# A change to a kernel

A Trainium2 kernel in raw Bass. Each change is traced through the code before it is run; then its result is given, and at the end why.

## The inputs

From the reference program:

~~~python
kernel_name = 'mk_adaln_attn_ffn_d1_seqx_r4_40bc87'
~~~

The reference program's inputs, by name, type and shape:

~~~text
x: float32 [64, 64, 1024]
cond_128: float32 [64, 128]
fside_S_0: float32 [64]
L0_cond_W0: float32 [128, 128]
L0_cond_b0: float32 [128]
L0_cond_W1: float32 [128, 128]
L0_cond_b1: float32 [128]
L0_cond_W2: float32 [128, 8]
L0_cond_b2: float32 [8]
L0_cond_weight: float32 [8, 64, 64, 1]
L0_cond_bias_k: float32 [8, 64]
L0_attn_Wq: float32 [1024, 32, 32]
L0_attn_bq: float32 [32, 32]
L0_attn_Wk: float32 [1024, 32, 1]
L0_attn_bk: float32 [32, 1]
L0_attn_Wv: float32 [1024, 32, 1]
L0_attn_bv: float32 [32, 1]
L0_cond2_weight: float32 [64, 16, 9]
L0_cond2_c_weight: float32 [64, 128]
L0_ffn_packed_weight: uint8 [512, 1024]
L0_ffn_scale: float32 []
L0_ffn_zero_point: float32 []
L0_ffn_bias: float32 [1024]
~~~

## The kernel

This version passes the check below. Parts that the changes do not touch are left out, as marked.

~~~python
import concourse.bass as bass
from concourse import mybir
from contextlib import ExitStack
F32 = mybir.dt.float32
F32R = mybir.dt.float32r
I32 = mybir.dt.int32
U8 = mybir.dt.uint8
U16 = mybir.dt.uint16
ALU = mybir.AluOpType
ACT = mybir.ActivationFunctionType
AX = mybir.AxisListType
P = 128
B, S, D = 64, 64, 1024
DH, NH = 32, 32
KE = 8
R = D // P
G, CG = 4, 16
TAPS, PAD = 9, 4
UB = 4
TU = 2
UT = UB * S
TN = UB // TU
NU = B // UB
NT = NU * TU
SLOTS = 16
SLICES = P // KE
W3 = 3 * DH
MW = P + 1
HALF = D // 2
ZLIM = 1000.0
NXT = 3
NXN = 3
# ... lines 33 to 38 stand in the diff
    AT[_name] = slice(NCOLS, NCOLS + _n)
    NCOLS += _n
def block_program(nc, xt_in, xc_in, cols, mix_w, wq, wvk, conv_w, ctx_w, packed_t, xn_in, bias_in, out):
    ctx = ExitStack()
    with ctx:
        def sb(name, shape, dt=F32):
            return ctx.enter_context(nc.sbuf_tensor(name, shape, dt))
        def ps(name):
            return ctx.enter_context(nc.psum_tensor(name, [P, 512], F32))
        def sem(name):
            return ctx.enter_context(nc.semaphore(name))
        xt = sb("xt", [P, NXT, R, UT])
        xn = sb("xn", [P, NXN, TU, D])
        bias_n = sb("bias_n", [P, D])
        xc = sb("xc", [P, 2, UB, G, MW])
        o_c = sb("o_c", [P, 2, UB, G, DH])
        c_hi = sb("c_hi", [P, UB, G, MW], F32R)
        c_lo = sb("c_lo", [P, UB, G, MW], F32R)
        w3 = sb("w3", [P, R, W3])
        z_own = sb("z_own", [P, NZ - 4, TU, W3])
        qkv_bias = sb("qkv_bias", [P, TU, W3])
        top_own = sb("top_own", [P, 2, TU, DH])
        prob = sb("prob", [P, TU, DH, DH])
        num = sb("num", [P, TU, DH])
        qkv_sb = sb("qkv_sb", [P, 2, TU, W3])
        col_sb = sb("col_sb", [P, W3])
        k_max = sb("k_max", [P, TU])
        k_min = sb("k_min", [P, TU])
        top2 = sb("top2", [P, TU, DH])
# ... lines 68 to 74 stand in the diff
        w_ffn = sb("w_ffn", [P, R, D], F32R)
        cw = sb("cw", [P, 2, G, P])
        cw_hi = sb("cw_hi", [P, 2, G, P], F32R)
        cw_lo = sb("cw_lo", [P, 2, G, P], F32R)
        mix_t = sb("mix_t", [P, NT, 2, S])
        packed = sb("packed", [P, R, HALF], U8)
        low4 = sb("low4", [P, R, HALF], U8)
        rest_hi = sb("rest_hi", [P, P], F32R)
        rest_lo = sb("rest_lo", [P, P], F32R)
        ident = sb("ident", [P, P])
        ones = sb("ones", [P, P])
        cols_sb = sb("cols_sb", [P, NCOLS])
        cond_sb, w0_sb, w1_sb, w2_sb, b0_sb, b1_sb, cbias_sb, sc, zero, own, b2_all, mixb_all, brow_all = (
            cols_sb[:, at] for at in AT.values())
        b2_sb = b2_all[0:B, :]
        mixb_sb = mixb_all[0:KE, :]
        brow_sb = brow_all[0:NH, :]
        att = sb("att", [B, 2, KE])
        att_s = sb("att_s", [B, 3])
        mix_bias = sb("mix_bias", [P, NT])
        u_bias = sb("u_bias", [P, G, B])
        cbs = sb("cbs", [P, G])
        zp = sb("zp", [P, 5])
        zi = sb("zi", [P, 1], I32)
# ... lines 99 to 110 stand in the diff
        p_f = [ps("p_f0"), ps("p_f1")]
        p_conv = [ps("p_conv0"), ps("p_conv1")]
        p_ut = [ps("p_ut0"), ps("p_ut1")]
        p_sm = [ps("p_sm0"), ps("p_sm1")]
        p_mixed = p_ut + p_f
        def mixed_ps():
            return p_sm[0][:, 0:TU * W3].rearrange("p (t w) -> p t w", t=TU)
        def qkv(a):
            return qkv_sb[:, a % 2, :, :]
        def z_ps(a):
            return (p_f[1] if a in Z_EARLY else p_sm[1])[:, 0:TU * W3]
        def z_sb(a):
            return z_own[:, a % NZ, :, :] if a % NZ < NZ - 4 else z_late[:, a % NZ - NZ + 4, :, :]
# ... lines 124 to 139 stand in the diff
        s_ctx = sem("s_ctx")
        s_pk = sem("s_pk")
        s_x = [sem(f"s_xt{i}") for i in range(NXT)]
        s_xn = [sem(f"s_xn{i}") for i in range(NXN)]
        s_bias = sem("s_bias")
        s_xc = [sem(f"s_xcl{i}") for i in range(2)]
        s_out = [sem(f"s_out{i}") for i in range(NXN)]
        s_ow = sem("s_ow")
# ... lines 148 to 156 stand in the diff
        s_act0 = sem("s_act0")
        s_att = sem("s_att")
# ... lines 159 to 163 left out
        s_w3 = sem("s_w3")
# ... lines 165 to 167 left out
        s_cbs = sem("s_cbs")
# ... lines 169 to 173 left out
        s_ub = sem("s_ub")
# ... lines 175 to 178 left out
        s_qkv = sem("s_qkv")
# ... lines 180 to 188 left out
        s_o = sem("s_o")
        s_xo = sem("s_xo")
        s_xb = sem("s_xb")
        s_add = sem("s_add")
        s_edge = sem("s_edge")
        s_ch = sem("s_ch")
        s_cl = sem("s_cl")
        s_cl1 = sem("s_cl1")
# ... lines 197 to 201 left out
        s_f = sem("s_f")
        s_res = sem("s_res")
        block = ctx.enter_context(nc.Block())
# ... lines 205 to 207 left out
        def unit_of(p):
            return max(p - 1, 0)
# ... lines 210 to 221 stand in the diff
            n = batches(p)
            return v[:, unit_of(p) % 2, :, n[0] * S:n[-1] * S + S].rearrange("p r (n g c) -> p g n r c", n=len(n), g=G)[:, g, :, :, :]
        def weights(nibble, half):
            return w_ffn[:, :, 512 * half:512 * half + 512].rearrange("p r (q e) -> p r q e", e=2)[:, :, :, nibble]
# ... lines 226 to 241 stand in the diff
                eng.wait_ge(s_res, 2 * k + 2)
# ... lines 243 to 255 stand in the diff
                eng.dma_start(packed[:, :, :], packed_t).then_inc(s_pk, 16)
            def load_conv_weights():
# ... lines 258 to 299 stand in the diff
            load_x(8)
            load_c(3)
            save_o(3, 0)
            save_o(3, 1)
            spread_o(3)
            load_c(4)
# ... lines 306 to 308 left out
            save_o(4, 0)
# ... lines 310 to 316 left out
            for i in range(5, NU + 2):
                d = i - 2
                if i < NU:
                    save_o(i, 0)
                    save_o(i, 1)
                if i - 3 in Z_AT.values() and unit_at(i - 3) + 2 < NU:
                    load_x(unit_at(i - 3) + 2)
                if i < NU:
                    spread_o(i)
                store(TU * (d - 1) + 1)
                if i < NU - 1:
                    load_c(i + 1)
                if d < NU:
# ... lines 330 to 341 stand in the diff
            eng.wait_ge(s_ident, 1)
# ... lines 343 to 351 stand in the diff
            eng.wait_ge(s_zp, 2)
            eng.tensor_copy(zp[:, 2:3], zi[:, :]).then_inc(s_zp, 1)
            eng.wait_ge(s_zp, 3)
            eng.tensor_tensor(zp[:, 3:4], zp[:, 2:3], zero, ALU.subtract).then_inc(s_zp, 1)
            eng.tensor_scalar(zp[:, 4:5], zp[:, 2:3], -1.0, None, ALU.mult).then_inc(s_zp, 1)
            eng.wait_ge(s_zp, 4)
            rest = zp[:, 3:4].broadcast_to([P, P])
            eng.tensor_copy(rest_hi[:, :], rest).then_inc(s_rest, 1)
# ... lines 360 to 383 stand in the diff
                eng.tensor_tensor(rows_of(c_lo, p, g), rows_of(xc[:, unit_of(p) % 2, :, :, :], p, g),
                                  rows_of(c_hi, p, g).bitcast(F32), ALU.subtract).then_inc(s_cl, 1)
            def x_bias(k):
                u = k // TU
                if k % TU == 0 and u:
                    eng.wait_ge(s_add, added(u + 1, G - 1))
                eng.wait_ge(s_xn[u % NXN], 16 * (u // NXN + 1))
                if k == 0:
                    eng.wait_ge(s_bias, 16)
                x = xn[:, u % NXN, k % TU, :]
                eng.tensor_tensor(x, x, bias_n[:, :], ALU.add).then_inc(s_xb, 1)
            def x_o(k):
                u, t = k // TU, k % TU
                eng.wait_ge(s_xb, k + 1)
                eng.wait_ge(s_o, k + 1)
                runs = xn[:, u % NXN, t, :].rearrange("p (d e) -> p d e", d=DH)
                eng.tensor_tensor(runs, runs, o_val(k).unsqueeze(2).broadcast_to([P, DH, D // DH]), ALU.add).then_inc(s_xo, 1)
            def subtract(a, t):
                eng.wait_ge(s_score, TU * a + t + 1)
                eng.wait_ge(s_top, 5 * a + 5)
                eng.tensor_tensor(prob[:, t, :, :], prob[:, t, :, :], top(a)[:, t, :].unsqueeze(2).broadcast_to([P, DH, DH]), ALU.subtract).then_inc(s_subp, 1)
            def split_conv_weights():
                eng.wait_ge(s_cw, 16)
                eng.tensor_copy(cw_hi[:, :, :, :], cw[:, :, :, :]).then_inc(s_cwh, 1)
                eng.wait_ge(s_cwh, 1)
# ... lines 409 to 422 stand in the diff
            x_o(1)
            c_low(1, 2)
            add_o(2, 0)
            add_o(2, 1)
            c_low(1, 3)
            add_o(2, 2)
            add_o(2, 3)
            x_bias(2)
            x_bias(3)
# ... lines 432 to 473 left out
        def _(eng):
            eng.dma_start(mixw, mix_w).then_inc(s_mw, 16)
            for n, bias in enumerate((b0_sb, b1_sb)):
                eng.wait_ge(s_pe0, n + 1)
                eng.activation(h_sb[:, n, :], p_sm[0][:, 64 * n:64 * n + 64], ACT.Gelu, bias=bias).then_inc(s_act0, 1)
            eng.wait_ge(s_att, 2)
            eng.activation(att[:, 1, :], att[:, 0, :], ACT.Exp, scale=-1.0, bias=att_s[:, 0:1], accum_out=att_s[:, 1:2]).then_inc(s_act0, 1)
            eng.wait_ge(s_wvk, 16)
            eng.activation(w3[:, :, DH:W3], wvk_home, ACT.Copy).then_inc(s_w3vk, 1)
            for j in range(4):
# ... lines 484 to 486 left out
                for h in range(2):
                    rows = slice(h * S, h * S + S)
                    eng.activation(mix_t[rows, :, h, CG * j:CG * j + CG].rearrange("p t s -> p s t"),
                                   p_mixed[j][rows, :].rearrange("p (s t) -> p s t", t=NT), ACT.Copy).then_inc(s_mixt, 1)
            def convert_weights(half, part):
                eng.wait_ge(s_nib, half + 1)
                eng.wait_ge(s_zp, 5)
                eng.activation(weights(half, part), (low4, packed)[half][:, :, 256 * part:256 * part + 256], ACT.Identity, bias=zp[:, 4:5]).then_inc(s_wf, 1)
            def z_copy(a):
# ... lines 496 to 502 left out
                else:
                    eng.activation(z_sb(a).rearrange("p t w -> p (t w)"), z_ps(a), ACT.Copy).then_inc(s_zc, 1)
            def exp(a, t):
# ... lines 506 to 510 left out
                eng.activation(flat, flat, ACT.Exp, scale=float(DH) ** -0.5).then_inc(s_exp, 1)
            def c_high(p, g):
                eng.wait_ge(s_add, added(p, g))
                if p == TU and g == 0:
                    eng.wait_ge(s_edge, 2)
                if p >= TU:
                    eng.wait_ge(s_conv, G * (p - 1) + g + 1)
                eng.activation(rows_of(c_hi, p, g), rows_of(xc[:, unit_of(p) % 2, :, :, :], p, g), ACT.Copy).then_inc(s_ch, 1)
            def u_copy(p, g):
# ... lines 520 to 522 left out
                else:
                    eng.wait_ge(s_ub, G)
                for i, n in enumerate(batches(p)):
                    bat = UB * unit_of(p) + n
                    ins = eng.activation(u_sb[:, g % 2, i * P:(i + 1) * P], p_conv[g % 2][:, i * P:(i + 1) * P], ACT.Identity,
                                         bias=u_bias[:, g, bat:bat + 1], scale=sc)
                ins.then_inc(s_u, 1)
            def u_high(p, g):
                eng.wait_ge(s_ut, G * p + g + 1)
                b = unit_of(p)
                if b >= 2:
                    eng.wait_ge(s_f, 4 * (b - 1))
                eng.activation(ut_view(u_hi, p, g), columns(p_ut[g % 2], p).rearrange("p (n r c) -> p n r c", n=len(batches(p)), r=R), ACT.Copy).then_inc(s_uh, 1)
            def bias_of_u():
                eng.wait_ge(s_cb, 1)
# ... lines 538 to 551 stand in the diff
            exp(0, 0)
            z_copy(1)
# ... lines 554 to 573 left out
            z_copy(4)
            c_high(1, 3)
# ... lines 576 to 582 stand in the diff
            exp(2, 0)
            u_high(1, 1)
# ... lines 585 to 655 left out
        def _(eng):
            eng.wait_ge(s_small, 16)
            eng.wait_ge(s_pe0, 3)
            eng.scalar_tensor_tensor(out=att[:, 0, :], in0=p_sm[0][0:B, 128:128 + KE], scalar=-1.0, in1=b2_sb, op0=ALU.mult, op1=ALU.subtract).then_inc(s_att, 1)
# ... lines 660 to 664 left out
            eng.tensor_scalar(att_r[:, :, :], att[:, 1, :].unsqueeze(1).broadcast_to([B, SLICES, KE]), att_s[:, 2:3], None, ALU.mult).then_inc(s_att, 1)
# ... lines 666 to 675 stand in the diff
            eng.tensor_copy(bias3[:, :], p_sm[1][:, 0:W3]).then_inc(s_b3, 1)
            eng.wait_ge(s_pe0, 6)
# ... lines 678 to 690 stand in the diff
                return v.unsqueeze(1).broadcast_to([P, DH, DH])
            def bias_of_qkv(a):
                for t in range(TU):
                    eng.scalar_tensor_tensor(out=qkv_bias[:, t, :], in0=col_sb[:, :], scalar=mix_bias[:, TU * a + t:TU * a + t + 1],
                                             in1=bias3[:, :], op0=ALU.mult, op1=ALU.add).then_inc(s_qb, 1)
            def softmax_top(a):
# ... lines 697 to 700 left out
                eng.tensor_tensor(qkv(a), mixed_ps(), qkv_bias[:, :, :], ALU.add).then_inc(s_qkv, 1)
                q, k = qkv(a)[:, :, 0:DH], qkv(a)[:, :, 2 * DH:W3]
                eng.wait_ge(s_qkv, a + 1)
                for dst, op in ((k_max, ALU.max), (k_min, ALU.min)):
                    eng.tensor_reduce(dst[:, :], k, AX.X, op).then_inc(s_top, 1)
                for n, (dst, src) in enumerate(((top(a), k_max), (top2[:, :, :], k_min))):
                    eng.wait_ge(s_top, 5 * a + n + 1)
                    eng.tensor_tensor(dst, q, src[:, :].unsqueeze(2).broadcast_to([P, TU, DH]), ALU.mult).then_inc(s_top, 1)
                eng.wait_ge(s_top, 5 * a + 4)
                eng.tensor_tensor(top(a), top(a), top2[:, :, :], ALU.max).then_inc(s_top, 1)
            def score(a, t):
                if a:
                    eng.wait_ge(s_num, TU * (a - 1) + t + 1)
                eng.tensor_tensor(prob[:, t, :, :], down(qkv(a)[:, t, 0:DH]), along(qkv(a)[:, t, 2 * DH:W3]), ALU.mult).then_inc(s_score, 1)
            def subtract(a, t):
                eng.wait_ge(s_score, TU * a + t + 1)
                eng.wait_ge(s_top, 5 * a + 5)
                eng.tensor_tensor(prob[:, t, :, :], prob[:, t, :, :], down(top(a)[:, t, :]), ALU.subtract).then_inc(s_sub, 1)
            def sum_exp(a, t):
                eng.wait_ge(s_exp, TU * a + t + 1)
                eng.tensor_reduce(den[:, t, :], prob[:, t, :, :], AX.X, ALU.add).then_inc(s_den, 1)
            def times_v(a, t):
                eng.wait_ge(s_den, TU * a + t + 1)
                eng.tensor_tensor(prob[:, t, :, :], prob[:, t, :, :], along(qkv(a)[:, t, DH:2 * DH]), ALU.mult).then_inc(s_pv, 1)
            def sum_v(a, t):
                eng.wait_ge(s_pv, TU * a + t + 1)
                eng.tensor_reduce(num[:, t, :], prob[:, t, :, :], AX.X, ALU.add).then_inc(s_num, 1)
            def divide(a, t):
                k = TU * a + t
# ... lines 730 to 753 stand in the diff
            def c_low(p, g):
                eng.wait_ge(s_ch, G * p + g + 1)
                eng.wait_ge(s_conv, G * (p - 1) + g + 1)
                eng.tensor_tensor(rows_of(c_lo, p, g), rows_of(xc[:, unit_of(p) % 2, :, :, :], p, g),
                                  rows_of(c_hi, p, g).bitcast(F32), ALU.subtract).then_inc(s_cl1, 1)
            def turn_u(p, g):
# ... lines 760 to 767 stand in the diff
                eng.tensor_tensor(ut_view(u_lo, p, g), columns(p_ut[g % 2], p).rearrange("p (n r c) -> p n r c", n=len(batches(p)), r=R),
                                  ut_view(u_hi, p, g).bitcast(F32), ALU.subtract).then_inc(s_ul, 1)
            def finish(k, half):
                eng.wait_ge(s_f, 2 * k + half + 1)
# ... lines 772 to 779 stand in the diff
                sum_v(a, t)
                divide(a, t)
            def scores(a):
                softmax_top(a)
                for t in range(TU):
                    score(a, t)
                    subtract(a, t)
# ... lines 787 to 801 left out
            subtract(0, 0)
            score(0, 1)
            sum_exp(0, 0)
            times_v(0, 0)
# ... lines 806 to 831 stand in the diff
            divide(1, 0)
# ... lines 833 to 926 left out
            for i in range(5, NU + 2):
# ... lines 928 to 954 left out
                if b < NU:
                    turn_u(b + 1, 2)
                if a + 1 < NU:
                    subtract(a + 1, 0)
                if b < NU:
                    turn_u(b + 1, 3)
                    u_low(b + 1, 2)
                finish(TU * d + 1, 0)
# ... lines 963 to 968 stand in the diff
            def keep_busy(bank, n):
                for _ in range(n):
                    mm(bank[:, 0:P], ones[:, :], ones[:, :], start=True, stop=True)
            def project(a, t, half=None):
                if t == 0 and not half:
# ... lines 974 to 976 left out
                    elif a == 2:
# ... lines 978 to 980 left out
                for r in range(R) if half is None else range(4 * half, 4 * half + 4):
                    last = mm(z_ps(a)[:, t * W3:(t + 1) * W3], xt[:, a % NXT, r, t * P:(t + 1) * P], w3[:, r, :], start=(r == 0), stop=(r == R - 1))
                if t == TU - 1 and half != 0:
                    last.then_inc(s_z, 1)
            def mix(a):
# ... lines 986 to 993 stand in the diff
            def conv(p, g):
# ... lines 995 to 998 left out
                if p == TU and g < 2:
                    eng.wait_ge(s_cl1, g + 1)
# ... lines 1001 to 1003 left out
                for shift in range(2):
                    for w, src in ((cw_hi, c_hi), (cw_hi, c_lo), (cw_lo, c_hi)):
# ... lines 1006 to 1024 stand in the diff
                        eng.wait_ge(s_rest, 2)
                    eng.wait_ge(s_ul, G * (k + 1 if k < TU else k // TU + 2))
# ... lines 1027 to 1068 stand in the diff
            mm(p_sm[0][:, B:2 * B], w1_sb, h_sb[:, 0, :], start=True, stop=True).then_inc(s_pe0, 1)
            eng.wait_ge(s_act0, 2)
            mm(p_sm[0][0:B, 128:128 + KE], h_sb[:, 1, :], w2_sb, start=True, stop=True).then_inc(s_pe0, 1)
            eng.wait_ge(s_att, 4)
            eng.wait_ge(s_ident, 2)
            eng.transpose(p_sm[0][:, 192:192 + B], att_r[:, :, :].rearrange("b q k -> b (q k)"), ident[0:B, 0:B]).then_inc(s_pe0, 1)
            eng.wait_ge(s_ones, 1)
            mm(p_sm[1][:, 0:W3], ones[0:NH, :], brow_sb, start=True, stop=True).then_inc(s_pe0, 1)
            eng.wait_ge(s_att, 5)
            eng.wait_ge(s_mw, 16)
            for n in range(4):
                for j in range(4):
                    rows = slice(32 * j, 32 * j + 32)
                    for h in range(2):
                        last = mm(p_mixed[j][h * S:h * S + S, P * n:P * n + P].rearrange("p (s t) -> p s t", s=4), mixw[rows, n, :], att_t[rows, :, h::2],
                                  start=True, stop=True)
                    if n == 3:
                        last.then_inc(s_mixed, 1)
            mm(p_sm[0][:, 256:256 + B], mixb_sb, att_t[0:KE, 0, :], start=True, stop=True).then_inc(s_pe0, 1)
            eng.wait_ge(s_flag, 1)
            inexact = eng.value_load(flag[0:1, 0:1], min_val=0, max_val=1)
            keep_busy(p_conv[0], 7)
            eng.wait_ge(s_x[0], 16)
            eng.wait_ge(s_w3vk, 1)
# ... lines 1093 to 1099 stand in the diff
                for t in range(TU):
                    last = mm(p_conv[t][:, 0:W3], xt[:, 0, r, t * P:(t + 1) * P], w3[:, r, :], start=(r == 0), stop=(r == R - 1))
            last.then_inc(s_z, 1)
# ... lines 1103 to 1109 left out
            project(2, 0, 0)
            project(2, 0, 1)
# ... lines 1112 to 1133 stand in the diff
            project(4, 1, 0)
            project(4, 1, 1)
# ... lines 1136 to 1215 left out
            for d in range(3, NU):
# ... lines 1217 to 1234 left out
                if d + 1 < NU:
# ... lines 1236 to 1239 left out
                linear(TU * d + 1, 3)
                linear(TU * d + 1, 4)
# ... lines 1242 to 1247 stand in the diff
    from concourse.bass_utils import run_bass_kernel_spmd
    def arr(name):
        return np.asarray(inputs[name])
    x = arr("x")
    x_t = x.reshape(NU, UT, P, R).transpose(0, 2, 3, 1)
    x_pad = np.concatenate([np.zeros((B, S, PAD), np.float32), x, np.zeros((B, S, R - PAD), np.float32)], axis=2)
    x_c = x_pad.reshape(NU, UB, G, CG, MW, R).transpose(0, 5, 3, 1, 2, 4)
    taps = arr("L0_cond2_weight").reshape(G, CG, CG, TAPS).transpose(3, 2, 0, 1)
    conv_w = np.zeros((R, CG, 2, G, R, CG), np.float32)
# ... lines 1257 to 1261 left out
    mixb = np.zeros((P, P), np.float32)
    mixb[0:KE] = np.tile(arr("L0_cond_bias_k"), (1, 2))
    brow = np.zeros((P, W3), np.float32)
    brow[0:NH, 0:DH] = arr("L0_attn_bq").T
    brow[0, DH:2 * DH] = arr("L0_attn_bv").reshape(DH)
    brow[0, 2 * DH:] = arr("L0_attn_bk").reshape(DH)
    mix_w = arr("L0_cond_weight").reshape(KE, 4, 4, 4, S).transpose(1, 3, 0, 2, 4).reshape(P, 4, S)
    own = (np.arange(P)[:, None] // KE % 4 == np.arange(4)).astype(np.float32)
    def rows(v):
        return np.broadcast_to(v.reshape(1, -1), (P, v.size))
    small = {"cond": arr("cond_128").T, "w0": arr("L0_cond_W0"), "w1": arr("L0_cond_W1"), "w2": arr("L0_cond_W2"),
             "b0": arr("L0_cond_b0").reshape(P, 1), "b1": arr("L0_cond_b1").reshape(P, 1),
# ... lines 1274 to 1280 stand in the diff
        "mix_w": mix_w,
# ... lines 1282 to 1288 stand in the diff
    }
    nc = bacc.Bacc("TRN2", target_bir_lowering=False, num_devices=1, dynamic_dma_scratch_size=2048)
    args = {}
    for name, a in arrays.items():
        arrays[name] = a = np.ascontiguousarray(a)
        args[name] = nc.dram_tensor(name + "_in", a.shape, mybir.dt.from_np(a.dtype), kind="ExternalInput").ap()
    args["out"] = nc.dram_tensor("out_0", (NU, TU, P, D), F32, kind="ExternalOutput").ap()
    block_program(nc, **args)
    r = run_bass_kernel_spmd(nc, [{name + "_in": a for name, a in arrays.items()}], core_ids=[0])
    return r.results[0]["out_0"].reshape(B, S, D)
~~~

## The check

Each version is built for the chip and then run in the instruction-level simulator with its race detector on. The run must end, and the outputs must be finite and agree with the reference within bounds. A version can fail by a data race, a semaphore race, a deadlock, NaN or inf, wrong values, a read of memory that it has not written, or a refusal by the build. The simulator fills memory that was never written with NaN and refuses most reads of bytes that still belong to an earlier tile.

## Change 1, to the kernel above

~~~diff
--- before.py
+++ after.py
@@ -33,6 +33,8 @@
 NZ = 12
 NP = NU + 1
 Z_EARLY = (1, 3, 5)
+HALVES = ((0, 512), (512, 1024))
+LAST = ((0, 512), (512, 768), (768, 1024))
 AT = {}
 NCOLS = 0
 for _name, _n in (("cond", B), ("w0", P), ("w1", P), ("w2", KE), ("b0", 1), ("b1", 1), ("cbias", G), ("scale", 1), ("zero", 1), ("own", 4), ("b2", KE), ("mixb", P), ("brow", W3)):
@@ -68,7 +70,6 @@
         den = sb("den", [P, TU, DH])
         rden = sb("rden", [P, TU, DH])
         o_sb = sb("o_sb", [P, 2, TU, DH])
-        o_first = sb("o_first", [P, TU, P + 2])
         u_sb = sb("u_sb", [P, 2, UB * P])
         u_hi = sb("u_hi", [P, 2, R, UT], F32R)
         u_lo = sb("u_lo", [P, 2, R, UT], F32R)
@@ -99,12 +100,11 @@
         flag = sb("flag", [1, 2], I32)
         bias3 = sb("bias3", [P, W3])
         early = u_sb[:, :, :].rearrange("p i t -> p (i t)")
-        ctx_sb = early[:, 0:G * P].rearrange("p (g o) -> p g o", g=G)
+        ctx_sb = early[:, 0:G * CG].rearrange("p (g c) -> p g c", g=G)
         att_r = early[0:B, G * P:G * P + P].rearrange("b (q k) -> b q k", k=KE)
         h_sb = early[:, 5 * P:6 * P].rearrange("p (n b) -> p n b", n=2)
         att_t = early[:, 6 * P:8 * P].rearrange("p (s b) -> p s b", s=4)
         wq_home = [xt[:, 1, :, :].rearrange("p r t -> p (r t)")] + [xn[:, c, :, :].rearrange("p t l -> p (t l)") for c in range(3)]
-        sel = o_c[:, :, :, :, :].rearrange("p i n g d -> p (i n g d)").rearrange("p (q r c) -> p q r c", r=R, c=CG)
         z_late = low4[:, :, :].rearrange("p r q -> p (r q)").bitcast(F32)[:, 0:4 * TU * W3].rearrange("p (a t w) -> p a t w", a=4, t=TU)
         wvk_home = prob[:, 1, 0:16, :].rearrange("p (r q) e -> p r (q e)", r=R)
         mixw = prob[:, 0, 0:8, :].rearrange("p d e -> p (d e)").rearrange("p (q i) -> p q i", i=S)
@@ -124,16 +124,12 @@
         def top(a):
             return top_own[:, a % 2, :, :]
         def o_val(k):
-            if k < TU:
-                return o_first[:, k, 1:P + 1].rearrange("p (d j) -> p d j", j=4)[:, :, 0]
             return o_sb[:, (k // TU) % 2, k % TU, :]
-        def copies(p, g):
-            return ((p_f[0], p_ut[0], p_ut[1], p_f[0]), (p_f[0], p_sm[0]) * 2)[p][g][:, 0:TN * MW].rearrange("p (n m) -> p n m", n=TN)
         col_ps = p_sm[1][:, 4 * W3:5 * W3]
-        o_dram = nc.dram_tensor("o_dram", [NU, UT, DH], F32).ap()
+        o_dram = nc.dram_tensor("o_dram", [NU, CG, UB * G, DH], F32).ap()
         s_small = sem("s_small")
         s_mw = sem("s_mw")
-        s_wq = [sem(f"s_wq{i}") for i in range(6)]
+        s_wq = [sem(f"s_wq{i}") for i in range(7)]
         s_wvk = sem("s_wvk")
         s_w3vk = sem("s_w3vk")
         s_cw = sem("s_cw")
@@ -148,9 +144,6 @@
         s_oc = [sem(f"s_oc{i}") for i in range(2)]
         s_ident = sem("s_ident")
         s_ones = sem("s_ones")
-        s_oz = sem("s_oz")
-        s_sel = sem("s_sel")
-        s_rep = sem("s_rep")
         s_cwh = sem("s_cwh")
         s_cwl = sem("s_cwl")
         s_pe0 = sem("s_pe0")
@@ -210,12 +203,21 @@
         def batches(p):
             return range(TN * p, TN * p + TN) if p < TU else range(UB)
         def added(p, g):
-            return G * p + g + 1 if p <= TU else 3 * G + 3 * (G * (p - 3) + g + 1)
+            n = G * p + g + 1
+            return 3 * n if p < TU else 6 * G + n - G * TU if p == TU else 7 * G + 3 * (n - G * 3)
+        def spread(p):
+            b = unit_of(p)
+            return 16 * (p + 1 if b == 0 else b // 2 + 2 if b % 2 == 0 else b // 2 + 1)
         def lowered(p, g):
             return G * p + g + 1 if p < TU else G * p + g - 1
         def rows_of(v, p, g):
             n = batches(p)
             return v[:, n[0]:n[-1] + 1, g, :]
+        def parts(k):
+            return LAST if k == NT - 1 else HALVES
+        def ffn_ps(k, n):
+            at, end = parts(k)[n]
+            return (p_f[0], p_f[1], p_conv[0])[n][:, 0:end - at]
         def columns(v, p):
             return v[:, 0:len(batches(p)) * P]
         def ut_view(v, p, g):
@@ -226,16 +228,22 @@
         @block.sync
         def _(eng):
             def load_x(u):
+                if u == 1:
+                    eng.wait_ge(s_w3, 2)
                 if u >= NXT:
                     eng.wait_ge(s_z, u - NXT + 1)
                 eng.dma_start(xt[:, u % NXT, :, :], xt_in[u]).then_inc(s_x[u % NXT], 16)
             def load_n(u):
+                if u < NXN:
+                    eng.wait_ge(s_w3, (4, 6, 9)[u])
                 if u >= NXN:
                     eng.wait_ge(s_out[u % NXN], 32 * (u // NXN))
                 eng.dma_start(xn[:, u % NXN, :, :], xn_in[u].rearrange("t p l -> p t l")).then_inc(s_xn[u % NXN], 16)
             def load_c(u):
                 if u >= 2:
                     eng.wait_ge(s_cl, lowered(u - 1, G - 1))
+                if u == 3:
+                    eng.wait_ge(s_cl1, 2)
                 eng.dma_start(xc[:, u % 2, :, :, :], xc_in[u]).then_inc(s_xc[u % 2], 16)
             def store(k):
                 u, t = k // TU, k % TU
@@ -243,13 +251,19 @@
                 eng.dma_start(out[u, t], xn[:, u % NXN, t, :]).then_inc(s_out[u % NXN], 16)
             def save_o(a, t):
                 eng.wait_ge(s_o, TU * a + t + 1)
-                eng.dma_start(o_dram[a, t * P:(t + 1) * P, :], o_sb[:, a % 2, t, :]).then_inc(s_ow, 16)
+                eng.dma_start(o_dram[a, :, t * TN * G:(t + 1) * TN * G, :].rearrange("c k d -> k c d"), o_sb[:, a % 2, t, :]).then_inc(s_ow, 16)
+            def spread_first(t):
+                eng.wait_ge(s_ow, 16 * (t + 1))
+                eng.dma_start(o_c[:, 0, t * TN:(t + 1) * TN, :, :].rearrange("p n g d -> p (n g d)"),
+                              o_dram[0, :, t * TN * G:(t + 1) * TN * G, :].rearrange("c k d -> c (k d)").unsqueeze(0).broadcast_to([R, CG, TN * G * DH])).then_inc(s_oc[0], 16)
             def spread_o(a):
-                eng.wait_ge(s_ow, 32 * a)
-                eng.wait_ge(s_add, added(max(a - 1, 1), G - 1))
-                for r in range(R if a > 1 else R // 2):
-                    eng.dma_start(o_c[r * CG:(r + 1) * CG, a % 2, :, :, :].rearrange("c n g d -> c (n g) d"),
-                                  o_dram[a].rearrange("(k c) d -> c k d", c=CG)).then_inc(s_oc[a % 2], 16)
+                eng.wait_ge(s_ow, 32 * (a + 1))
+                if a >= 2:
+                    eng.wait_ge(s_add, added(a - 1, G - 1))
+                if a == 3:
+                    eng.wait_ge(s_edge, 2)
+                eng.dma_start(o_c[:, a % 2, :, :, :].rearrange("p n g d -> p (n g d)"),
+                              o_dram[a].rearrange("c k d -> c (k d)").unsqueeze(0).broadcast_to([R, CG, UB * G * DH])).then_inc(s_oc[a % 2], 16)
             def load_bias():
                 eng.dma_start(bias_n[:, :], bias_in).then_inc(s_bias, 16)
             def load_packed():
@@ -258,42 +272,44 @@
                 eng.dma_start(cw[:, :, :, :], conv_w).then_inc(s_cw, 16)
             def load_context():
                 eng.dma_start(ctx_sb[:, :, :], ctx_w).then_inc(s_ctx, 16)
-            def load_wq(n, r, c, at):
-                eng.dma_start(wq_home[c][:, at:at + len(r) * D], wq[:, r[0]:r[-1] + 1, :]).then_inc(s_wq[n], 16)
+            def load_wq(n, r, c, at, d=(0, DH)):
+                eng.dma_start(wq_home[c][:, at:at + (len(r) - 1) * D + (d[1] - d[0]) * NH],
+                              wq[:, r[0]:r[-1] + 1, d[0] * NH:d[1] * NH]).then_inc(s_wq[n], 16)
+            load_wq(0, (0, 1), 0, 0)
             eng.dma_start(cols_sb[:, :], cols).then_inc(s_small, 16)
+            load_wq(1, (2, 3), 1, 0)
             eng.dma_start(wvk_home, wvk).then_inc(s_wvk, 16)
-            load_wq(0, (0, 1), 0, 0)
-            load_wq(1, (2, 3), 1, 0)
             load_x(0)
             load_wq(2, (4,), 2, 0)
             load_wq(3, (5,), 2, D)
             load_wq(4, (6,), 3, 0)
-            load_wq(5, (7,), 3, D)
-            load_packed()
-            eng.wait_ge(s_w3, 2)
+            load_wq(5, (7,), 3, D, (0, DH // 2))
+            load_wq(6, (7,), 3, D + D // 2, (DH // 2, DH))
             load_x(1)
             load_x(2)
+            load_packed()
             load_conv_weights()
+            load_c(0)
             load_context()
-            load_c(0)
+            load_x(3)
+            load_x(4)
             load_c(1)
-            eng.wait_ge(s_w3, 4)
+            load_x(5)
             load_n(0)
-            load_x(3)
+            save_o(0, 0)
+            spread_first(0)
             load_bias()
-            load_x(4)
-            load_x(5)
+            save_o(0, 1)
+            spread_first(1)
             load_x(6)
             save_o(1, 0)
             save_o(1, 1)
             spread_o(1)
-            eng.wait_ge(s_w3, 6)
             load_n(1)
             load_c(2)
             load_x(7)
             save_o(2, 0)
             save_o(2, 1)
-            eng.wait_ge(s_w3, 8)
             load_n(2)
             spread_o(2)
             store(0)
@@ -330,12 +346,11 @@
                     store(TU * d)
                 if i < NU:
                     load_n(i)
-            for half in range(2):
-                eng.wait_ge(s_res, 2 * NT - 1 + half)
-                eng.dma_start(out[NU - 1, TU - 1, :, 512 * half:512 * half + 512],
-                              xn[:, (NU - 1) % NXN, TU - 1, 512 * half:512 * half + 512]).then_inc(s_out[(NU - 1) % NXN], 16)
+            for n, (at, end) in enumerate(LAST):
+                eng.wait_ge(s_res, 2 * NT - 1 + n)
+                eng.dma_start(out[NU - 1, TU - 1, :, at:end], xn[:, (NU - 1) % NXN, TU - 1, at:end]).then_inc(s_out[(NU - 1) % NXN], 16)
             for n in range(NXN):
-                eng.wait_ge(s_out[n], 32 * len(range(n, NU, NXN)) + (16 if n == (NU - 1) % NXN else 0))
+                eng.wait_ge(s_out[n], 32 * len(range(n, NU, NXN)) + (32 if n == (NU - 1) % NXN else 0))
         @block.gpsimd
         def _(eng):
             eng.memset(ident[:, :], 0.0).then_inc(s_ident, 1)
@@ -343,9 +358,9 @@
             eng.affine_select(out=ident[:, :], in_=ident[:, :], compare_op=ALU.not_equal, fill=1.0,
                               base=0, pattern=[[-1, P]], channel_multiplier=1).then_inc(s_ident, 1)
             eng.memset(ones[:, :], 1.0).then_inc(s_ones, 1)
-            eng.memset(o_first[:, :, :], 0.0).then_inc(s_oz, 1)
             eng.memset(mix_t[:, :, :, :], 0.0).then_inc(s_mixz, 1)
             eng.wait_ge(s_small, 16)
+            eng.tensor_scalar(cbs[:, :], cbias_sb, sc, None, ALU.mult).then_inc(s_cbs, 1)
             eng.tensor_scalar(zp[:, 1:2], zero, ZLIM, -ZLIM, ALU.min, ALU.max).then_inc(s_zp, 1)
             eng.wait_ge(s_zp, 1)
             eng.tensor_copy(zi[:, :], zp[:, 1:2]).then_inc(s_zp, 1)
@@ -360,24 +375,23 @@
             eng.wait_ge(s_rest, 1)
             eng.tensor_tensor(rest_lo[:, :], rest, rest_hi[:, :].bitcast(F32), ALU.subtract).then_inc(s_rest, 1)
             def add_o(p, g):
-                b = unit_of(p)
-                x4 = xc[:, b % 2, :, g, 1:MW].rearrange("p n (d j) -> p n d j", j=4)
-                x0 = xc[:, b % 2, :, g, 0:P].rearrange("p n (d j) -> p n d j", j=4)
-                o = o_c[:, b % 2, :, g, :]
+                b, n = unit_of(p), len(batches(p))
+                x = rows_of(xc[:, b % 2, :, :, :], p, g)
+                x4 = x[:, :, 1:MW].rearrange("p n (d j) -> p n d j", j=4)
+                x0 = x[:, :, 0:P].rearrange("p n (d j) -> p n d j", j=4)
+                o = o_c[:, b % 2, batches(p)[0]:batches(p)[-1] + 1, g, :]
                 if g == 0:
                     eng.wait_ge(s_xc[b % 2], 16 * (b // 2 + 1))
-                    eng.wait_ge(s_oc[b % 2], 16 * R * ((b + 1) // 2))
+                    eng.wait_ge(s_oc[b % 2], spread(p))
                 else:
                     eng.wait_ge(s_add, added(p, g - 1))
-                eng.tensor_tensor(x4[:, :, :, 0:3], x4[:, :, :, 0:3], o.unsqueeze(3).broadcast_to([P, UB, DH, 3]), ALU.add).then_inc(s_add, 1)
+                eng.tensor_tensor(x4[:, :, :, 0:3], x4[:, :, :, 0:3], o.unsqueeze(3).broadcast_to([P, n, DH, 3]), ALU.add).then_inc(s_add, 1)
                 if p == TU:
                     return
                 eng.tensor_tensor(x4[0:64, :, :, 3], x4[0:64, :, :, 3], o[0:64], ALU.add).then_inc(s_add, 1)
                 eng.wait_ge(s_add, added(p, g) - 2)
                 eng.tensor_tensor(x0[64:P, :, :, 0], x0[64:P, :, :, 0], o[64:P], ALU.add).then_inc(s_add, 1)
             def c_low(p, g):
-                if p >= TU:
-                    eng.wait_ge(s_add, added(p, min(g + 1, G - 1)))
                 eng.wait_ge(s_ch, G * p + g + 1)
                 if p >= TU:
                     eng.wait_ge(s_conv, G * (p - 1) + g + 1)
@@ -409,14 +423,22 @@
                 eng.tensor_tensor(cw_lo[:, :, :, :], cw[:, :, :, :], cw_hi[:, :, :, :].bitcast(F32), ALU.subtract).then_inc(s_cwl, 1)
             split_conv_weights()
             subtract(0, 1)
+            subtract(1, 0)
+            add_o(0, 0)
+            add_o(0, 1)
             c_low(0, 0)
-            subtract(1, 0)
-            x_bias(0)
+            add_o(0, 2)
             c_low(0, 1)
+            add_o(0, 3)
             c_low(0, 2)
             subtract(1, 1)
             c_low(0, 3)
+            add_o(1, 0)
+            x_bias(0)
+            add_o(1, 1)
             c_low(1, 0)
+            add_o(1, 2)
+            add_o(1, 3)
             x_o(0)
             c_low(1, 1)
             x_bias(1)
@@ -538,14 +560,6 @@
                 eng.wait_ge(s_cbs, 1)
                 for g in range(G):
                     eng.activation(u_bias[:, g, :], p_ut[0][:, B * g:B * g + B], ACT.Identity, bias=cbs[:, g:g + 1], scale=sc).then_inc(s_ub, 1)
-            def spread_half():
-                eng.wait_ge(s_ow, 32)
-                eng.wait_ge(s_add, TU * G)
-                for r in range(R // 2, R):
-                    eng.dma_start(o_c[r * CG:(r + 1) * CG, 1, :, :, :].rearrange("c n g d -> c (n g) d"),
-                                  o_dram[1].rearrange("(k c) d -> c k d", c=CG)).then_inc(s_oc[1], 16)
-            eng.wait_ge(s_ident, 2)
-            eng.activation(sel[:, :, :, :], ident[:, :].rearrange("p (q c) -> p q c", c=CG).unsqueeze(2).broadcast_to([P, TN * G, R, CG]), ACT.Copy).then_inc(s_sel, 1)
             z_copy(0)
             convert_weights(0, 0)
             convert_weights(0, 1)
@@ -576,7 +590,6 @@
             u_copy(0, 3)
             u_copy(1, 0)
             u_high(0, 3)
-            spread_half()
             convert_weights(1, 1)
             u_copy(1, 1)
             u_high(1, 0)
@@ -666,10 +679,10 @@
             eng.wait_ge(s_pe0, 4)
             eng.tensor_tensor(att_t[:, :, :], p_sm[0][:, 192:192 + B].unsqueeze(1).broadcast_to([P, 4, B]),
                               own.unsqueeze(2).broadcast_to([P, 4, B]), ALU.mult).then_inc(s_att, 1)
-            def sum_heads(n, r, c, at):
+            def sum_heads(n, r, c, at, d=(0, DH)):
                 eng.wait_ge(s_wq[n], 16)
-                eng.tensor_reduce(w3[:, r[0]:r[-1] + 1, 0:DH],
-                                  wq_home[c][:, at:at + len(r) * D].rearrange("p (t d h) -> p t d h", t=len(r), h=NH),
+                eng.tensor_reduce(w3[:, r[0]:r[-1] + 1, d[0]:d[1]],
+                                  wq_home[c][:, at:at + len(r) * (d[1] - d[0]) * NH].rearrange("p (t d h) -> p t d h", t=len(r), h=NH),
                                   AX.X, ALU.add).then_inc(s_w3, len(r))
             sum_heads(0, (0, 1), 0, 0)
             eng.wait_ge(s_pe0, 5)
@@ -678,13 +691,13 @@
             for h in range(2):
                 eng.tensor_copy(mix_bias[h * S:h * S + S, :], p_sm[0][h * S:h * S + S, 256 + h:256 + B:2]).then_inc(s_mixb, 1)
             sum_heads(1, (2, 3), 1, 0)
-            eng.tensor_scalar(cbs[:, :], cbias_sb, sc, None, ALU.mult).then_inc(s_cbs, 1)
             eng.wait_ge(s_zp, 4)
             eng.tensor_scalar(flag[0:1, 0:1], zp[0:1, 3:4], 0.0, None, ALU.not_equal).then_inc(s_flag, 1)
             sum_heads(2, (4,), 2, 0)
             sum_heads(3, (5,), 2, D)
             sum_heads(4, (6,), 3, 0)
-            sum_heads(5, (7,), 3, D)
+            sum_heads(5, (7,), 3, D, (0, DH // 2))
+            sum_heads(6, (7,), 3, D + D // 2, (DH // 2, DH))
             def down(v):
                 return v.unsqueeze(2).broadcast_to([P, DH, DH])
             def along(v):
@@ -730,24 +743,13 @@
                 eng.reciprocal(rden[:, t, :], den[:, t, :]).then_inc(s_rden, 1)
                 eng.wait_ge(s_num, k + 1)
                 eng.wait_ge(s_rden, k + 1)
-                if a == 0:
-                    eng.wait_ge(s_oz, 1)
-                    eng.tensor_tensor(o_first[:, t, 1:P + 1].rearrange("p (d j) -> p d j", j=4), num[:, t, :].unsqueeze(2).broadcast_to([P, DH, 4]),
-                                      rden[:, t, :].unsqueeze(2).broadcast_to([P, DH, 4]), ALU.mult).then_inc(s_o, 1)
-                    return
-                if a >= 3:
+                if a >= 2:
                     eng.wait_ge(s_xo, TU * (a - 1))
-                    eng.wait_ge(s_ow, 32 * (a - 2))
+                    eng.wait_ge(s_ow, 32 * (a - 1))
                 eng.tensor_tensor(o_val(k), num[:, t, :], rden[:, t, :], ALU.mult).then_inc(s_o, 1)
-            def add_first(p, g):
-                if p == 0 and g == 0:
-                    eng.wait_ge(s_xc[0], 16)
-                eng.wait_ge(s_rep, G * p + g + 1)
-                x = rows_of(xc[:, 0, :, :, :], p, g)
-                eng.tensor_tensor(x, copies(p, g), x, ALU.add).then_inc(s_add, 1)
             def add_edges():
                 eng.wait_ge(s_xc[1], 16)
-                eng.wait_ge(s_oc[1], 16 * R)
+                eng.wait_ge(s_oc[1], spread(TU))
                 for rows, at in ((slice(0, 64), 1), (slice(64, P), 0)):
                     x = xc[rows, 1, :, :, at:at + P].rearrange("p n g (d j) -> p n g d j", j=4)[:, :, :, :, 3 * at]
                     eng.tensor_tensor(x, x, o_c[rows, 1, :, :, :], ALU.add).then_inc(s_edge, 1)
@@ -760,8 +762,6 @@
                 eng.wait_ge(s_u, G * p + g + 1)
                 if G * p + g >= 2:
                     eng.wait_ge(s_ul, G * p + g - 1)
-                else:
-                    eng.wait_ge(s_add, g + 2)
                 eng.transpose(columns(p_ut[g % 2], p), columns(u_sb[:, g % 2, :], p)).then_inc(s_ut, 1)
             def u_low(p, g):
                 eng.wait_ge(s_uh, G * p + g + 1)
@@ -772,8 +772,9 @@
                 if half == 0:
                     eng.wait_ge(s_xo, k + 1)
                     eng.wait_ge(s_xb, k + 1)
-                x = xn[:, (k // TU) % NXN, k % TU, 512 * half:512 * half + 512]
-                eng.tensor_tensor(x, p_f[half][:, :], x, ALU.add).then_inc(s_res, 1)
+                at, end = parts(k)[half]
+                x = xn[:, (k // TU) % NXN, k % TU, at:end]
+                eng.tensor_tensor(x, ffn_ps(k, half), x, ALU.add).then_inc(s_res, 1)
             def attend(a, t):
                 sum_exp(a, t)
                 times_v(a, t)
@@ -806,26 +807,18 @@
             sum_v(0, 0)
             divide(0, 0)
             softmax_top(1)
-            add_first(0, 0)
             sum_exp(0, 1)
             score(1, 0)
             times_v(0, 1)
-            add_first(0, 1)
             sum_v(0, 1)
-            add_first(0, 2)
-            add_first(0, 3)
             divide(0, 1)
             score(1, 1)
             sum_exp(1, 0)
             turn_u(0, 0)
             times_v(1, 0)
-            add_first(1, 0)
-            add_first(1, 1)
             turn_u(0, 1)
             sum_v(1, 0)
             u_low(0, 0)
-            add_first(1, 2)
-            add_first(1, 3)
             sum_exp(1, 1)
             turn_u(0, 2)
             times_v(1, 1)
@@ -963,6 +956,7 @@
                 if b < NU:
                     u_low(b + 1, 3)
             finish(NT - 1, 1)
+            finish(NT - 1, 2)
         @block.tensor
         def _(eng):
             mm = eng.matmul
@@ -986,8 +980,6 @@
                 eng.wait_ge(s_zc, a + 1)
                 if a:
                     eng.wait_ge(s_qkv, a)
-                if a == 2:
-                    eng.wait_ge(s_add, TU * G)
                 for t in range(TU):
                     last = mm(mixed_ps()[:, t, :], mix_t[:, TU * a + t, :, :].rearrange("p h s -> p (h s)"), z_sb(a)[:, t, :], start=True, stop=True)
                 last.then_inc(s_mix, 1)
@@ -1006,19 +998,17 @@
                         last = mm(columns(p_conv[g % 2], p), w[:, shift, g, :], rows_of(src, p, g)[:, :, shift:shift + P], start=(n == 0), stop=(n == 5))
                         n += 1
                 last.then_inc(s_conv, 1)
-            def product(k, half, r, u, **flags):
-                t = k % TU
-                return mm(p_f[half][:, :], u[:, (k // TU) % 2, r, t * P:(t + 1) * P], w_ffn[:, r, 512 * half:512 * half + 512], **flags)
-            def open_bank(k, half):
-                if k:
-                    eng.wait_ge(s_res, 2 * k + half - 1)
-                elif half == 0:
-                    eng.wait_ge(s_add, TU * G - 1)
-                else:
+            def product(k, part, r, u, **flags):
+                t, (at, end) = k % TU, parts(k)[part]
+                return mm(ffn_ps(k, part), u[:, (k // TU) % 2, r, t * P:(t + 1) * P], w_ffn[:, r, at:end], **flags)
+            def open_bank(k, part):
+                if k and part < 2:
+                    eng.wait_ge(s_res, 2 * k + part - 1)
+                elif part == 1:
                     eng.wait_ge(s_zc, Z_EARLY[-1] + 1)
-                product(k, half, 0, u_hi, start=True, stop=False)
+                product(k, part, 0, u_hi, start=True, stop=False)
             def linear(k, slot):
-                half, n = slot // 4, slot % 4
+                part, n = slot // 4, slot % 4
                 if slot == 0:
                     if k == 0:
                         eng.wait_ge(s_wf, 3)
@@ -1027,42 +1017,28 @@
                     open_bank(k, 0)
                 for r in (2 * n, 2 * n + 1):
                     if r:
-                        product(k, half, r, u_hi, start=False, stop=False)
+                        product(k, part, r, u_hi, start=False, stop=False)
                     if r < R - 1:
-                        product(k, half, r, u_lo, start=False, stop=False)
+                        product(k, part, r, u_lo, start=False, stop=False)
                     else:
-                        if half == 0:
+                        if part == 0:
                             if k == 0:
                                 eng.wait_ge(s_wf, 4)
-                            open_bank(k, 1)
+                            for m in range(1, len(parts(k))):
+                                open_bank(k, m)
                             with eng.If(inexact != 0):
                                 for q in range(R):
                                     for u in (u_hi, u_lo):
                                         for w in (rest_hi, rest_lo):
-                                            for h in range(2):
-                                                mm(p_f[h][:, :], u[:, (k // TU) % 2, q, (k % TU) * P:(k % TU) * P + P],
-                                                   w[:, :].unsqueeze(1).broadcast_to([P, 4, P]), start=False, stop=False)
-                        product(k, half, r, u_lo, start=False, stop=True).then_inc(s_f, 1)
+                                            for m, (at, end) in enumerate(parts(k)):
+                                                mm(ffn_ps(k, m), u[:, (k // TU) % 2, q, (k % TU) * P:(k % TU) * P + P],
+                                                   w[:, :].unsqueeze(1).broadcast_to([P, (end - at) // P, P]), start=False, stop=False)
+                        product(k, part, r, u_lo, start=False, stop=True).then_inc(s_f, 1)
             def context():
                 eng.wait_ge(s_ctx, 16)
                 for g in range(G):
-                    last = mm(p_ut[0][:, B * g:B * g + B], ctx_sb[:, g, :], cond_sb, start=True, stop=True)
+                    last = mm(p_ut[0][:, B * g:B * g + B], ctx_sb[:, g, :].unsqueeze(1).broadcast_to([P, R, CG]), cond_sb, start=True, stop=True)
                 last.then_inc(s_cb, 1)
-            def copy_o(p, g):
-                if g == 0:
-                    eng.wait_ge(s_o, p + 1)
-                    if p == 0:
-                        eng.wait_ge(s_sel, 1)
-                        eng.wait_ge(s_ub, G)
-                    else:
-                        eng.wait_ge(s_qkv, 2)
-                if p or g == 3:
-                    eng.wait_ge(s_add, 1 if p == 0 else max(G, G + g - 1))
-                for n in range(TN):
-                    for h in range(2):
-                        last = mm(copies(p, g)[h * S:h * S + S, n, :], sel[:, n * G + g, 4 * h:4 * h + 4, :].rearrange("p r c -> p (r c)"),
-                                  o_first[:, p, h:h + MW], start=True, stop=True)
-                last.then_inc(s_rep, 1)
             eng.wait_ge(s_small, 16)
             mm(p_sm[0][:, 0:B], w0_sb, cond_sb, start=True, stop=True).then_inc(s_pe0, 1)
             eng.wait_ge(s_act0, 1)
@@ -1093,7 +1069,7 @@
             eng.wait_ge(s_b3, 1)
             eng.wait_ge(s_mixb, 2)
             for r in range(R):
-                eng.wait_ge(s_w3, r + 1)
+                eng.wait_ge(s_w3, r + 1 if r < R - 1 else R + 1)
                 last = mm(col_ps, ones[:, :], w3[:, r, :], start=(r == 0), stop=(r == R - 1))
                 if r == R - 1:
                     last.then_inc(s_col, 1)
@@ -1112,22 +1088,13 @@
             mix(1)
             project(2, 1, 0)
             project(2, 1, 1)
-            copy_o(0, 0)
-            copy_o(0, 1)
-            copy_o(0, 2)
-            keep_busy(p_conv[0], 5)
             project(3, 0, 0)
-            copy_o(0, 3)
             project(3, 0, 1)
             conv(0, 0)
             project(3, 1, 0)
             project(3, 1, 1)
-            copy_o(1, 0)
             conv(0, 1)
-            copy_o(1, 1)
             conv(0, 2)
-            copy_o(1, 2)
-            copy_o(1, 3)
             conv(0, 3)
             project(4, 0, 0)
             project(4, 0, 1)
@@ -1242,6 +1209,10 @@
                 linear(TU * d + 1, 5)
                 linear(TU * d + 1, 6)
                 linear(TU * d + 1, 7)
+            linear(NT - 1, 8)
+            linear(NT - 1, 9)
+            linear(NT - 1, 10)
+            linear(NT - 1, 11)
 def kernel(**inputs):
     import numpy as np
     from concourse import bacc
@@ -1274,7 +1245,7 @@
              "cbias": np.tile(arr("fside_S_0").reshape(G, CG).T, (R, 1)),
              "scale": rows(arr("L0_ffn_scale")), "zero": rows(arr("L0_ffn_zero_point")), "own": own, "b2": rows(arr("L0_cond_b2")),
              "mixb": mixb, "brow": brow}
-    ctx_w = arr("L0_cond2_c_weight").T.reshape(P, G, 1, CG)
+    ctx_w = arr("L0_cond2_c_weight").T.reshape(P, G, CG)
     arrays = {
         "xt_in": x_t, "xc_in": x_c.reshape(NU, P, UB, G, MW),
         "cols": np.concatenate([small[name] for name in AT], axis=1),
@@ -1282,7 +1253,7 @@
         "wq": arr("L0_attn_Wq").reshape(P, R, DH * NH),
         "wvk": np.concatenate([arr("L0_attn_Wv").reshape(P, R, DH), arr("L0_attn_Wk").reshape(P, R, DH)], axis=2),
         "conv_w": conv_w.reshape(P, 2, G, P),
-        "ctx_w": np.broadcast_to(ctx_w, (P, G, R, CG)).reshape(P, G, P),
+        "ctx_w": ctx_w,
         "packed_t": arr("L0_ffn_packed_weight").T.reshape(4, 32, 4, 2, HALF).transpose(2, 1, 0, 3, 4).reshape(P, R, HALF),
         "xn_in": x.reshape(NU, TU, P, D),
         "bias_in": rows(arr("L0_ffn_bias")),
~~~

### Trace

1. Hunks in order.
- Constants: `HALVES` and `LAST` are added.
- Buffers: `o_first` and `sel` go; `ctx_sb` shrinks to 64 columns; `o_dram` becomes [NU, CG, UB*G, DH].
- Semaphores: `s_wq` grows to 7; `s_oz`, `s_sel`, `s_rep` go.
- Helpers: `added` is recounted; `spread`, `parts`, `ffn_ps` are new.
- Sync: `load_x` and `load_n` take `s_w3` waits; `save_o`, `spread_o`, new `spread_first`; reordered preamble; three final stores.
- GpSimd: `cbs` moves here; `add_o` also serves p=0,1; one wait leaves `c_low`.
- Scalar: `spread_half` and the `sel` fill go.
- Vector: `sum_heads` is split; `divide` is simplified; `add_first` goes; `turn_u` loses a wait; `finish` takes three parts.
- Tensor: `copy_o` goes; `product`/`open_bank`/`linear` take parts; the context stationary operand is broadcast; slots 8..11 are added.
- Host: `ctx_w` is unbroadcast.

2. Do the `s_add` counts agree? For p=0,1 `add_o` increments 3 times per g, so `added(0,0)=3`, `added(0,3)=12`, `added(1,3)=24`. For p=2 it returns after one: 25..28. For p=3, `7*4 + 3*(13-12)` = 31, and g=3 gives 40. The counts match the increments.

3. Are the right elements added? Partition r*16+c at column m holds index 8m+r-4. For r<4 the head value is (m-1)//4, the `x4` view. For r>=4 it is m//4, the `x0` view. Columns 1..3 mod 4 agree for both. `x4[0:64,...,3]` and `x0[64:P,...,0]` supply the rest, and `rows_of` restricts p=0 to batches 0,1 and p=1 to 2,3, as does the slice of `o_c`. Values are right.

4. `o_dram` layout: token t*128+k*16+c is saved to [c, t*8+k, :], and the spread reads row c as (k d) into `o_c`'s (n g d). With k = n*4+g this matches. The source repeats 8 times over r, which the Trainium skill's DMA page allows for a source. Operand shapes differ in rank only; the passing `load_wq` also moves [P,2,D] into a flat row.

5. The Wq split. Reduces 5 and 6 write `w3[:,7,0:16]` and `[:,7,16:32]`, each adding 1, so `s_w3` ends at 9. PE waits `R + 1` = 9 at r=7. `xt[1]` is freed at 2, `xn[0]` at 4, `xn[1]` at 6, `xn[2]` at 9, matching `load_x(1)` and `(4, 6, 9)[u]`. These reuses are guarded.

6. `o_sb` reuse. `divide(2,·)` overwrites slot 0 and waits `s_xo >= 2` and `s_ow >= 32`. `save_o(1,·)` is issued after `spread_first(1)` has waited for 32, so only unit 0's saves make up the 32. For a=3 the wait is 64, and sync waits 64 in `spread_o(1)` before `save_o(2,0)`. Both hold.

7. `o_c` reuse. `spread_o(2)` waits `added(1,3)=24`, after all reads of slot 0. `spread_o(3)` waits 28 and `s_edge >= 2`. `spread_o(4)` waits 40. `spread_o(1)` has a fresh slot, since `sel` no longer lies there.

8. Is there a cycle? `add_o(0,0)` needs `spread_first(0)`, which needs `s_o >= 1`. On sync the loads before it need `s_z` up to 3, and `project(2,...)` precedes `conv(0,0)` on PE. `load_x(6)` needs `s_z >= 4`; PE passes `conv(0,0)` first, which needs `c_low(0,0)`, already fed. `subtract(1,0)` needs `score(1,0)`, which needs `exp(0,1)`, fed by `subtract(0,1)`. `add_o(1,0)` needs `s_o >= 2`, and `divide(0,1)` depends on no later GpSimd item. No cycle shows; part of the Scalar order is left out.

9. PSUM. `open_bank(0,0)` has no wait now; `p_f[0]` was last used by `p_mixed[2]`, whose Scalar copy signals `s_mixt`; the wait for that, before `mix(0)`, is in left-out lines. `turn_u(0,0)` waits `s_u`, and Scalar issues `u_copy` after `bias_of_u` and the mixed copies. Part 2 of the last k takes `p_conv[0]`; `linear` waits on `s_ul`, behind every conv copy. The accumulation groups lie in three different banks, so no start clears another's bits. `s_f` and `s_res` reach 2k+3 with slots 8..11 and `finish(NT - 1, 2)`. The last `s_out` sum gains one more 16, matching three stores.

10. `c_low` loses its own `s_add` wait. It still waits `s_ch`, and `c_high` waits `added(p, g)`, so the sums it reads are complete. The moved `cbs` follows `s_small >= 16`, which covers both its inputs. The context stationary operand is a stride-0 free pattern of 128 columns; the partition still comes from dim 0. The Trainium skill does not say this is refused.

11. Now `s_oc[0]`. `spread_first(0)` does `.then_inc(s_oc[0], 16)`; `spread_first(1)` does the same on the same semaphore. `spread(0)` = 16 and `spread(1)` = 32. So `add_o(0,0)` waits for a partial total. Does anything hold `spread_first(1)` until `spread_first(0)` has landed? Between them sync runs `load_bias()`, `save_o(0, 1)` (waits `s_o >= 2`) and `s_ow >= 32`. Neither wait involves `s_oc[0]`. `s_o` = 2 comes from `divide(0, 1)` on Vector, which depends on `exp(0,1)` and `subtract(0, 1)`, and GpSimd issues that before `add_o(0, 0)`. No edge leads from `s_oc[0]` or `s_add` back to it.

12. No wait on `s_oc[0]` therefore stands between the two spreads. The Trainium skill's "DMA: Bandwidth & Descriptors" says two DMAs on one queue are not ordered in completion, and that a shared semaphore can reach its threshold from a mix of both transfers' increments. With the 8-row source, 8 of each spread's 16 increments are immediate excess increments. The wait for 16 in `add_o(0, 0)` is thus not tied to the first spread by any wait on `s_oc[0]`. The `s_wq` list, by contrast, gives each load its own semaphore, and every other wait on `s_oc` is separated by `s_add` or `s_edge`.

13. Weighing. Counts, layout, slot reuse, PSUM banks and the queue order close on printed lines. What stays open is the wait for 16 on `s_oc[0]`, where the two spreads' increments are unordered. This ordering is missing on every schedule. A detector judging order rather than timing would report the semaphore first. The lesser risk is a build refusal of the broadcast stationary operand. The forecast is a semaphore race.

Verdict before the run: it fails with a semaphore race (chance of passing: 35 in 100).

### Result

The version was refused by the build.

~~~text
AssertionError: matmul: the stationary operand (lhsT) lowers to [[1024, 128], [0, 8], [1, 16]], which must be a [K, M] pattern with exactly one free dimension (got 3 dims including the partition dim); slice or rearrange lhsT so its free dims merge (the compiler back end: "RHS AP can only have one free dimension")
  line 1267, in kernel: block_program(nc, **args)
  line 960, in block_program: @block.tensor
  line 1084, in _: context()
  line 1040, in context: last = mm(p_ut[0][:, B * g:B * g + B], ctx_sb[:, g, :].unsqueeze(1).broadcast_to([P, R, CG]), cond_sb, start=True, stop=True)
~~~

## Trying a fix

The message gives the stationary operand as `[[1024, 128], [0, 8], [1, 16]]`: 1024 is the row of `u_sb`, 8 is `R` at step 0 and 16 is `CG`. A step of 0 cannot merge with the 16 columns, and only one free dimension is allowed. The change set this off by shrinking `ctx_sb` and `ctx_w` and broadcasting in `context()`. A repair can supply 128 adjacent columns. Expanding on GpSimd, from a buffer that fits in the space `o_first` left, keeps the small load; output slices of 16 partitions would break the 32-partition column tiles. Separately, step 11 found that `spread_first(1)` can raise `s_oc[0]` during the wait for 16; the build stopped before testing it. Holding the second spread until `s_oc[0]` is 16 closes that too.

~~~diff
--- before.py
+++ after.py
@@ -71,4 +71,5 @@
         rden = sb("rden", [P, TU, DH])
         o_sb = sb("o_sb", [P, 2, TU, DH])
+        ctx_raw = sb("ctx_raw", [P, G, CG])
         u_sb = sb("u_sb", [P, 2, UB * P])
         u_hi = sb("u_hi", [P, 2, R, UT], F32R)
@@ -101,5 +102,5 @@
         bias3 = sb("bias3", [P, W3])
         early = u_sb[:, :, :].rearrange("p i t -> p (i t)")
-        ctx_sb = early[:, 0:G * CG].rearrange("p (g c) -> p g c", g=G)
+        ctx_sb = early[:, 0:G * P].rearrange("p (g o) -> p g o", g=G)
         att_r = early[0:B, G * P:G * P + P].rearrange("b (q k) -> b q k", k=KE)
         h_sb = early[:, 5 * P:6 * P].rearrange("p (n b) -> p n b", n=2)
@@ -135,4 +136,5 @@
         s_cw = sem("s_cw")
         s_ctx = sem("s_ctx")
+        s_ctxw = sem("s_ctxw")
         s_pk = sem("s_pk")
         s_x = [sem(f"s_xt{i}") for i in range(NXT)]
@@ -255,4 +257,6 @@
             def spread_first(t):
                 eng.wait_ge(s_ow, 16 * (t + 1))
+                if t:
+                    eng.wait_ge(s_oc[0], 16 * t)
                 eng.dma_start(o_c[:, 0, t * TN:(t + 1) * TN, :, :].rearrange("p n g d -> p (n g d)"),
                               o_dram[0, :, t * TN * G:(t + 1) * TN * G, :].rearrange("c k d -> c (k d)").unsqueeze(0).broadcast_to([R, CG, TN * G * DH])).then_inc(s_oc[0], 16)
@@ -272,5 +276,5 @@
                 eng.dma_start(cw[:, :, :, :], conv_w).then_inc(s_cw, 16)
             def load_context():
-                eng.dma_start(ctx_sb[:, :, :], ctx_w).then_inc(s_ctx, 16)
+                eng.dma_start(ctx_raw[:, :, :], ctx_w).then_inc(s_ctx, 16)
             def load_wq(n, r, c, at, d=(0, DH)):
                 eng.dma_start(wq_home[c][:, at:at + (len(r) - 1) * D + (d[1] - d[0]) * NH],
@@ -423,4 +427,6 @@
                 eng.tensor_tensor(cw_lo[:, :, :, :], cw[:, :, :, :], cw_hi[:, :, :, :].bitcast(F32), ALU.subtract).then_inc(s_cwl, 1)
             split_conv_weights()
+            eng.wait_ge(s_ctx, 16)
+            eng.tensor_copy(ctx_sb.rearrange("p g (r c) -> p g r c", c=CG), ctx_raw[:, :, :].unsqueeze(2).broadcast_to([P, G, R, CG])).then_inc(s_ctxw, 1)
             subtract(0, 1)
             subtract(1, 0)
@@ -1036,7 +1042,7 @@
                         product(k, part, r, u_lo, start=False, stop=True).then_inc(s_f, 1)
             def context():
-                eng.wait_ge(s_ctx, 16)
+                eng.wait_ge(s_ctxw, 1)
                 for g in range(G):
-                    last = mm(p_ut[0][:, B * g:B * g + B], ctx_sb[:, g, :].unsqueeze(1).broadcast_to([P, R, CG]), cond_sb, start=True, stop=True)
+                    last = mm(p_ut[0][:, B * g:B * g + B], ctx_sb[:, g, :], cond_sb, start=True, stop=True)
                 last.then_inc(s_cb, 1)
             eng.wait_ge(s_small, 16)
~~~

`ctx_sb[:, g, :]` is again one run of 128 columns, and `s_ctxw` orders the expansion before its reads. The new buffer takes 256 bytes per partition where `o_first` freed 1040. The context load needs only `s_w3 >= 2` before it, so the GpSimd wait closes no cycle. The second spread now follows the increments that `add_o(0, 0)` counts. Left-out waits that relied on removed semaphores are the main remaining risk. Chance of passing: 76 in 100.

The patched version failed with a data race.

~~~text
RaceCondition: Serialization hazard (Pool instruction with Q7 core 0 reading SBUF partitions 64-79 then Pool instruction with Q7 core 4 reading SBUF partitions 64-79): the earlier instruction is Pool instruction #28 and engine Pool is only synchronized with Pool instructions through #26 when the current instruction issues; two Q7 cores both reading, or both writing, the same 16 SBUF partitions at the same time can corrupt data and hang the Pool engine (seen on trn2 hardware). Make the Pool engine wait for the earlier instruction's completion before it issues the current one.
Earlier instruction:
I-388 :  PL TensorTensor wait:S[s_add]>=4 out=[dt.float32@xc_set+264321:[[4128, 64], [516, 2], [4, 32]]] in=[dt.float32@xc_set+264321:[[4128, 64], [516, 2], [4, 32]], dt.float32@o_c_set+65568:[[1024, 64], [128, 2], [1, 32]]] op=AluOpType.add  update:S[s_add]++1
Current instruction:
[cut]
~~~

### A second try, on top of the first

The build now passes, so the first fault is gone and another that it hid shows. The earlier instruction, waiting for `s_add` >= 4 = `added(0, 1) - 2`, is the last addition of `add_o(0, 1)`; it starts at partition 64, so its core 0 serves 64-79. The current instruction is cut. Next on Pool comes `c_low(0, 0)`, whose core 4 serves 64-79 and which waits only for `s_ch` >= 1, reached through `added(0, 0)`. The change put such additions into p = 0, 1 and removed the `s_add` wait of `c_low`. A repair must restore it for every p. The same slip stands in `x_bias(0)` after `add_o(1, 0)` and `x_o(0)` after `add_o(1, 3)`; these need `added(1, 0)` = 15 and `added(1, 3)` = 24.

~~~diff
--- before.py
+++ after.py
@@ -397,4 +397,5 @@
                 eng.tensor_tensor(x0[64:P, :, :, 0], x0[64:P, :, :, 0], o[64:P], ALU.add).then_inc(s_add, 1)
             def c_low(p, g):
+                eng.wait_ge(s_add, added(p, min(g + 1, G - 1)))
                 eng.wait_ge(s_ch, G * p + g + 1)
                 if p >= TU:
@@ -408,4 +409,5 @@
                 eng.wait_ge(s_xn[u % NXN], 16 * (u // NXN + 1))
                 if k == 0:
+                    eng.wait_ge(s_add, added(1, 0))
                     eng.wait_ge(s_bias, 16)
                 x = xn[:, u % NXN, k % TU, :]
@@ -415,4 +417,6 @@
                 eng.wait_ge(s_xb, k + 1)
                 eng.wait_ge(s_o, k + 1)
+                if k == 0:
+                    eng.wait_ge(s_add, added(1, G - 1))
                 runs = xn[:, u % NXN, t, :].rearrange("p (d e) -> p d e", d=DH)
                 eng.tensor_tensor(runs, runs, o_val(k).unsqueeze(2).broadcast_to([P, DH, D // DH]), ALU.add).then_inc(s_xo, 1)
~~~

Each full-width Pool instruction printed after an addition that starts at partition 64 now waits for that addition. The awaited additions of p = 0 and 1 stand earlier in Pool order, so these waits close no cycle. For p >= `TU` the restored line is the one the passing kernel had. A fault in the later, left-out order, or one on Scalar or PE after the removed semaphores, could still show. Chance of passing: 77 in 100.

The patched version passed the check.

The run confirms that the patched version builds and finishes without a reported race and with values in bounds; it was not run on a chip. No run tested alone the `s_oc[0]` wait, or the waits in `x_bias` and `x_o`. "A repair must restore it for every p" is inexact: the line stood under `if p >= TU:`, and at p = `TU` `add_o` makes only full-width additions. The faults are cured; for `s_oc[0]`, a semaphore each in `spread_first` would also do.

## Why change 1 failed

The rule that decides the build refusal is the one the message states: exactly one free dimension for the stationary operand. Two free dimensions merge only where the outer step equals the inner count times the inner step. Before the change the host had replicated the columns in memory, so a slice of `ctx_sb` was a single run.

The second fault falls under another rule. In a Pool instruction the Q7 cores are counted from the operand's start partition, and program order does not hold one core back for another. An addition that starts at partition 64 and a full-width instruction after it can thus put two cores on the same 16 partitions, so a wait must stand between them. Before the change `add_first` made the additions of p = 0 and 1 on Vector, `add_o` ran on Pool only from `TU` on, and the `s_add` wait in `c_low` covered its half-width additions.

The trace in hindsight. Step 10 went wrong twice. It called the operand a "stride-0 free pattern of 128 columns" and never wrote out its two free dimensions. The host hunk, which drops the replication over R, pointed at the same line. It also judged the wait that leaves `c_low` only by whether the sums are complete, and not by which Q7 core touches which partitions; the first try's run showed that fault. Step 13 ranked a build refusal as "the lesser risk", although a refusal comes before any race can be seen. It also said that the PSUM banks and the queue order close on printed lines, while steps 8 and 9 rest in part on left-out ones.

Steps 11 and 12 name another fault, the two first spreads on `s_oc[0]`. No run tested it, since the failing version was never built and the first try already ordered the spreads. It is right that no wait on `s_oc[0]` stands between the spreads, and the patched version holds the second spread until `s_oc[0]` is 16. With slowest dims 128 and 8, k is 8, and 8 of the 16 increments are posted at once.

To carry over. When a change replaces a replicated matmul stationary operand by a `broadcast_to` view, write out its [step, count] pairs and check that the free dims merge into one. Two DMAs that can be in flight together should not share a semaphore when one is waited for at a partial total. When Pool instructions start at different partitions, check which core serves each group of 16, and wait between those that differ.
